# A change to a kernel

A Trainium2 kernel in Tile for eight cores. Each change is traced through the code before it is run; then its result is given, and at the end why.

## The inputs

From the reference program:

~~~python
kernel_name = 'mk_macaron_d1_jaxref_r2_a7ff87'
~~~

The reference program's inputs, by name, type and shape, before any split over the cores:

~~~text
L0_attn_x: bfloat16 [1, 4096, 1024]
L0_attn_W_in: bfloat16 [2048, 1024]
L0_attn_conv_w: bfloat16 [1024, 4]
L0_attn_conv_b: bfloat16 [1024]
L0_attn_W_xproj: bfloat16 [96, 1024]
L0_attn_W_dt: bfloat16 [1024, 64]
L0_attn_b_dt: bfloat16 [1024]
L0_attn_A_log: bfloat16 [1024, 16]
L0_attn_Dskip: bfloat16 [1024]
L0_attn_W_out: bfloat16 [1024, 1024]
L0_ffn_weight: bfloat16 [1024, 1024]
L0_ffn_bias: bfloat16 [1024]
~~~

## The kernel

This version passes the check below. Parts that the changes do not touch are left out, as marked.

~~~python
from contextlib import ExitStack
import concourse.bass as bass
import concourse.tile as tile
from concourse import mybir
from concourse.masks import make_identity
F32 = mybir.dt.float32
BF16 = mybir.dt.bfloat16
F16 = mybir.dt.float16
ALU = mybir.AluOpType
AF = mybir.ActivationFunctionType
AX = mybir.AxisListType
P = 128
D = 1024
KB = D // P
NST = 16
# ... lines 16 to 21 stand in the diff
    ch = ("core_a", "core_b", "hbm")
    return {
        "L0_attn_W_in": (None, ch),
        "L0_attn_W_out": (None, ch),
        "L0_ffn_weight": (None, ch),
        "L0_attn_conv_w": (ch, None),
        "L0_attn_conv_b": (ch,),
        "L0_attn_W_xproj": (None, ch),
        "L0_attn_W_dt": (ch, None),
# ... lines 31 to 34 left out
def kernel(tc, ins, outs):
    nc = tc.nc
    ins = {k: v[tuple(slice(None) for _ in v.shape)] for k, v in ins.items()}
    outs = [o[tuple(slice(None) for _ in o.shape)] for o in outs]
    pid = nc.sync.partition_id()
    x_d = ins["L0_attn_x"].rearrange("a t d -> (a t) d")
    out_d = outs[0].rearrange("a t d -> (a t) d")
    bc_d = [nc.dram_tensor(f"bc_scratch{c}", [96, CT], F16) for c in range(NCH)]
    with ExitStack() as es:
        const = es.enter_context(tc.tile_pool(name="const", bufs=1))
        work = es.enter_context(tc.tile_pool(name="work", bufs=2))
        stage = es.enter_context(tc.tile_pool(name="stage", bufs=4))
        scanp = es.enter_context(tc.tile_pool(name="scanp", bufs=3))
        bcp = es.enter_context(tc.tile_pool(name="bcp", bufs=4))
        psw = es.enter_context(tc.tile_pool(name="psw", bufs=2, space=bass.MemoryType.PSUM))
        psy = es.enter_context(tc.tile_pool(name="psy", bufs=1, space=bass.MemoryType.PSUM))
# ... lines 51 to 57 stand in the diff
        state = {"lock": None, "table": None}
        chosen = {}
        HOP = 0.2
        class Op:
            def __init__(
                self, eng, dur=0.0, deps=(), sets=None, lat=0.0, table=None, lock=None, unlock=None, dma=0.0, pre=0.0,
                post=0.0,
            ):
                self.alts = [(eng, dur, 0.0)] if isinstance(eng, str) else eng
                self.deps, self.sets, self.lat, self.table = deps, sets, lat, table
                self.lock, self.unlock, self.dma, self.pre, self.post = lock, unlock, dma, pre, post
        def Load(dma, deps=(), sets=None):
            return Op("SP", 0.4, deps=deps, sets=sets, dma=dma, pre=0.95, post=0.95)
        class Agent:
            def __init__(self, gen, prio):
                self.gen, self.prio, self.last = gen, prio, 0.0
                self.req = next(gen)
            def best(self):
                r = self.req
                t = self.last if r.deps == () else 0.0
                for d in r.deps:
                    if d not in ev:
                        return None
                    t = max(t, ev[d])
                if r.lock is not None:
                    if state["lock"] is not None:
                        return None
                    t = max(t, land.get(r.lock, 0.0))
                out = None
                for eng, dur, pen in r.alts:
                    d = dur
                    if eng == "ACT" and r.table and r.table != state["table"]:
                        d += 1.3
                    start = max(t, free[eng])
                    key = start + d + pen
                    if out is None or key < out[0]:
                        out = (key, start, d, eng)
                return out
        def run():
            while agents:
                pick = None
                for a in agents:
                    b = a.best()
                    if b is None:
                        continue
                    k = (b[1], a.prio)
                    if pick is None or k < pick[0]:
                        pick = (k, a, b)
# ... lines 106 to 113 stand in the diff
                if r.sets:
                    ev[r.sets] = a.last
                if eng == "ACT" and r.table:
                    state["table"] = r.table
                if r.lock is not None:
                    state["lock"] = a
                if r.unlock:
                    state["lock"] = None
                    land[r.unlock] = a.last
                chosen["eng"] = eng
                try:
                    a.req = next(a.gen)
                except StopIteration:
                    agents.remove(a)
        def collective(shared_outs, bodies, names, stream, dma, shared_ins=(), afters=None, gate=()):
            yield Op("POOL", 0.15, deps=gate, sets=names[0] + "sig", lock=stream, dma=0.02, pre=0.35, post=0.35)
            with tc.collective(
                replica_groups=GROUP, shared_outs=shared_outs, shared_ins=list(shared_ins), sems=len(bodies), stream=stream
            ) as cc:
                for i, (body, name) in enumerate(zip(bodies, names)):
                    deps = (names[0] + "sig",) + ((afters[i],) if afters else ())
                    yield Op(
                        "POOL", 0.12, deps=deps, sets=name, dma=dma[i] if isinstance(dma, tuple) else dma, pre=0.35, post=0.2,
                        unlock=stream if i == len(bodies) - 1 else None,
                    )
                    body(cc, cc.sems[i])
        def send_op(out, in_, **kw):
            def body(cc, sem):
# ... lines 142 to 152 stand in the diff
                afters=afters, gate=gate,
            )
        wfn = bcp.tile([P, KB, P], BF16, name="wfn", tag="cc")
        xt = [stage.tile([P, D], BF16, name="xt") for _ in range(NCH)]
        winn = bcp.tile([P, 2 * KB, P], BF16, name="winn", tag="bb")
        won = bcp.tile([P, KB, P], BF16, name="won", tag="cc")
        w_in = ins["L0_attn_W_in"].rearrange("(b p) i -> p b i", p=P)
        nc.sync.dma_start(wfn[:], ins["L0_ffn_weight"].rearrange("(b p) i -> p b i", p=P))
        nc.sync.dma_start(xt[0][:], x_d[bass.ds(pid * P, P), :])
        nc.sync.dma_start(winn[:, 0:KB, :], w_in[:, 0:KB, :])
        def load_col(name, key, w=1):
            raw = const.tile([P, w], BF16, name=name + "_r")
            src = ins[key]
# ... lines 166 to 170 left out
        for name, key, w in (
            ("cw", "L0_attn_conv_w", 4), ("cb", "L0_attn_conv_b", 1), ("bdt", "L0_attn_b_dt", 1),
            ("alog", "L0_attn_A_log", NST), ("dsk", "L0_attn_Dskip", 1),
        ):
# ... lines 175 to 179 left out
        biasr = const.tile([P, D], BF16, name="biasr")
        nc.gpsimd.memset(biasr[:], 0.0)
        nc.sync.dma_start(biasr[0:1, :], ins["L0_ffn_bias"].unsqueeze(0))
        ident = const.tile([P, P], BF16, name="ident")
# ... lines 184 to 186 left out
        mhalf = const.tile([P, 1], F32, name="mhalf")
# ... lines 188 to 190 left out
        e0 = const.tile([P, P], BF16, name="e0")
# ... lines 192 to 196 left out
        amat = const.tile([P, NST], F32, name="amat")
        cdiag = const.tile([P, 4, P], BF16, name="cdiag")
        ddiag = const.tile([P, P], BF16, name="ddiag")
        cw, cb, bdt, alog, dsk = (cols[k][1] for k in ("cw", "cb", "bdt", "alog", "dsk"))
        wfT = const.tile([P, KB, D], BF16, name="wfT")
        winu = const.tile([P, KB, D], BF16, name="winu")
        winz = const.tile([P, KB, D], BF16, name="winz")
        woutT = const.tile([P, KB, D], BF16, name="woutT")
# ... lines 205 to 208 left out
        sh = const.tile([P, 1], F32, name="sh")
        wsh = {
            "f": work.tile([P, D], BF16, name="wshf", tag="x2", bufs=2),
            "u": work.tile([P, D], BF16, name="wshu", tag="xnTc", bufs=1),
            "z": work.tile([P, D], BF16, name="wshz", tag="yT", bufs=1),
            "o": work.tile([P, D], BF16, name="wsho", tag="yr", bufs=1),
        }
        def scale_chain():
            yield Op("DVE", 0.65, deps=("wfn",), sets="acc0")
            nc.vector.tensor_reduce(
                acc[:, 0:1], wfn[:, 0:4, :], axis=AX.XY, op=ALU.add, apply_absolute_value=True
            )
            yield Op("ACT", 0.6, deps=("wfn",), sets="acc1")
            junk = work.tile([P, 512], BF16, name="junk", tag="uT", bufs=1)
            nc.scalar.activation(
                junk[:], wfn[:, 4:8, :].rearrange("p b i -> p (b i)"), AF.Abs, accum_out=acc[:, 1:2]
            )
        def late_loads():
            yield Load(1.46, deps=("tot",), sets="winzn")
            nc.sync.dma_start(winn[:, KB:, :], w_in[:, KB:, :])
            yield Load(0.8, sets="xt1")
            nc.sync.dma_start(xt[1][:], x_d[bass.ds(pid * P + CT, P), :])
            yield Op("DVE", 0.15, deps=("a0x1n",))
            for t in (won[:, 0, 0:1], xt[2][:, 0:1], xt[3][:, 0:1]):
                nc.vector.memset(t, 0.0)
# ... lines 234 to 241 stand in the diff
            for j in range(KB):
                nc.tensor.transpose(pt[:, j, :], src[:, j, :], ident[:])
            w = KB // nev
            for h in range(nev):
                yield Op("ACT", 0.9 / nev + 0.05, deps=(sets + "pt",), sets=sets + (str(h) if nev > 1 else ""))
                nc.scalar.copy(
                    wsh[key][:, h * w * P : (h + 1) * w * P],
                    pt[:, h * w : (h + 1) * w, :].rearrange("p b i -> p (b i)"),
                )
        def ternarise():
            yield Op("PE", 0.25, deps=("accs",))
            accp = bank("pc")
# ... lines 254 to 256 left out
            yield Op("DVE", 0.6, sets="tot")
            nc.vector.tensor_reduce(sh[:], accp[:, :16], axis=AX.X, op=ALU.add)
            nc.vector.tensor_scalar(nth[:], sh[:], -1.0, -0.5 * W_EPS, ALU.mult, ALU.add)
# ... lines 260 to 264 left out
            for h in range(2):
                sl = slice(h * 4, h * 4 + 4)
# ... lines 267 to 272 left out
                pt = bank("pb", (P, 4, P), BF16)
# ... lines 274 to 277 left out
        def small_consts():
# ... lines 279 to 283 left out
            yield Op("DVE", 1.0)
            nc.vector.tensor_scalar_mul(amat[:], amat[:], -1.0)
            for k in range(4):
                nc.vector.tensor_scalar_mul(cdiag[:, k, :], ident[:], cw[:, k : k + 1])
            nc.vector.tensor_scalar_mul(ddiag[:], ident[:], dsk[:, 0:1])
            yield Op("PE", 0.3)
            pt = bank("pb", (P, P), BF16)
            nc.tensor.transpose(pt[:, :96], wxn[:], ident[:96, :96])
            pt2 = bank("pb", (P, P), BF16)
            nc.tensor.transpose(pt2[:64, :], wdn[:], ident[:])
            yield Op("ACT", 0.4, sets="consts")
            nc.scalar.copy(wxT[:], pt[:, :96])
            nc.scalar.copy(wdT[:64, :], pt2[:64, :])
        def stats_dve(halves, tag, key):
            st = work.tile([P, 2, 6], F32, name="st" + tag)
            for h in range(2):
                nc.vector.bn_stats(st[:, h, :], halves[h])
            mv = work.tile([P, 2], F32, name="mv" + tag)
# ... lines 302 to 357 stand in the diff
            sl = slice(h * 512, h * 512 + 512)
            ps = bank(tag)
            nc.tensor.matmul(ps[:], e0[:], biasr[:, sl], start=True, stop=False)
            nc.tensor.matmul(ps[:], ident[:], src[:, sl], start=False, stop=False)
            for k in range(KB):
                nc.tensor.matmul(ps[:], xnT[:, k, :], wfT[:, k, sl], start=False, stop=(k == KB - 1))
            return ps
        x1nTs, ubufs, zTs, ucs, dts, dtus, yps = {}, {}, {}, {}, {}, {}, {}
        def proj_half(w, x1nT, h, tag):
            ps = bank(tag, (P, 4, P))
            for j in range(4):
                ob = h * 4 + j
                for k in range(KB):
                    nc.tensor.matmul(
                        ps[:, j, :], w[:, k, ob * P : ob * P + P], x1nT[:, k, :], start=(k == 0), stop=(k == KB - 1)
                    )
            return ps
        ln1 = {}
        def ln1_stats():
            for c in range(NCH):
                yield Op("DVE", 1.65, deps=(f"xt{c}",), sets=f"ln1{c}")
                ln1[c] = stats_dve(halves_of(xt[c]), f"l{c}", None)
# ... lines 380 to 386 stand in the diff
            pss = [ffn_half(x1, xnT, 0, "pa")]
            yield Op("PE", 2.9, deps=(k + "xn", "wfT1"), sets=k + "f1")
            pss.append(ffn_half(x1, xnT, 1, "pa"))
            x1nT = yield from evac_norm(
                pss, (k + "f0", k + "f1"), x1, "x1nT", None, F16, True, "x1nT", k + "x1n", "pa"
            )
            x1nTs[c] = x1nT
            uT = work.tile([P, KB, P], F16, name="uT", bufs=1)
            yield Op("PE", 2.6, deps=(k + "x1n", "winu"), sets=k + "u0")
# ... lines 396 to 410 stand in the diff
            yield Op("PE", 2.6, deps=gate + ("winz",) + ((f"c{c - 2}yg",) if c >= 2 else ()), sets=k + "0")
            zps[c] = [proj_half(winz, x1nTs[c], 0, "pa")]
            yield Op("PE", 2.6, sets=k + "1")
            zps[c].append(proj_half(winz, x1nTs[c], 1, "pa"))
            if fin:
                yield Op("ACT", 1.14, table="silu", sets=k)
                silu_z(c)
        def silu_z(c):
            zT = stage.tile([P, KB, P], F16, name="zT", bufs=2)
            zTs[c] = zT
            for h in range(2):
                nc.scalar.activation(zT[:, h * 4 : h * 4 + 4, :], zps[c][h][:], AF.Silu)
        def stage_b(c, with_z=True, gate=()):
            k = f"b{c}"
            yield Op("DVE", 0.1, deps=gate + (f"a{c}ub", "consts"))
            ub = ubufs[c]
            if c == 0:
                nc.vector.memset(ub[:, 0:16], 0.0)
            else:
                nc.vector.tensor_copy(ub[:, 0:16], ubufs[c - 1][:, CT : CT + 16])
            yield Op("PE", 2.2, sets=k + "cv")
            pcv = []
            for h in range(2):
                ps = bank("pb")
                for kk in range(4):
                    o = 13 + kk + h * 512
                    nc.tensor.matmul(ps[:], cdiag[:, kk, :], ub[:, o : o + 512], start=(kk == 0), stop=(kk == 3))
                pcv.append(ps)
            yield Op(
                "ACT", 2.3 if with_z else 1.14, table="silu", deps=(k + "cv",) + ((f"z{c}1",) if with_z else ()),
                sets=k + "silu",
            )
            uc = work.tile([P, CT], F16, name="uc")
            ucs[c] = uc
            for h in range(2):
# ... lines 446 to 461 stand in the diff
                    shd[:], pr[:], remote_sem=sem, reduce="R (S p) f -> S p f", op=ALU.add
                )
                cc.wait_inc(sem, inc, acquire=[shd[:]], acquire_for_writing=[pr[:]])
            xd = work.tile([96, CT], F16, name="xd", bufs=1)
            bcd = bc_d[c][:, :]
            pat = "R p f -> S (R p) f"
            yield from collective(
# ... lines 469 to 475 stand in the diff
            for h in range(2):
                ps = bank("pb")
                nc.tensor.matmul(ps[:], wdT[:], xd[:, h * 512 : h * 512 + 512], start=True, stop=True)
                pds.append(ps)
            yield Op(
                "ACT", 1.14, table="softplus", deps=(k + "pd",) + ((f"da{(c - 1) * NST - 1}",) if c >= 2 else ()),
                sets=k + "dt",
            )
            dt = work.tile([P, CT], F32, name="dt")
            dts[c] = dt
            for h in range(2):
                nc.scalar.activation(dt[:, h * 512 : h * 512 + 512], pds[h][:], AF.Softplus, bias=bdt[:, 0:1])
            yield Op(
                "DVE", 1.14, deps=(k + "dt",) + ((f"b_{(c - 1) * NST - 1}",) if c >= 2 else ()), sets=k + "dtu"
            )
# ... lines 491 to 532 stand in the diff
                for i in range(np_):
                    yield Op(
                        "PE", 5.8 / np_, deps=(k + "xn",) + ((k + f"e{i - 2}",) if i >= 2 else ()), sets=k + f"f{i}"
                    )
# ... lines 537 to 661 stand in the diff
        def start_of(c):
            return (f"s{c * NST}",)
        ev.update(start=0.0, wfn=3.5, xt0=4.4, winun=6.0, cols=7.5)
        free["DMA"] = 6.0
        az = seq(
            stage_a(0), stage_a(1, gate=("b0cv",)), stage_z(0, True), stage_a(2, gate=start_of(0)), stage_z(1, True),
            stage_a(3, gate=start_of(1)), stage_z(2, True), stage_z(3, True),
        )
        bch = seq(
            stage_b(0, False), stage_b(1, False, gate=("b0dtu",)), stage_b(2, False, gate=("y0",)),
            stage_b(3, False, gate=(f"y{NST}",)),
        )
        scale_ag = allgather([accs[:]], [acc[:]], ["accs"], "w", 0.05, afters=["acc1"], gate=("start",))
        wag = allgather(
            [wfT[:, :, 0:512], wfT[:, :, 512:], winu[:], winz[:]],
            [wsh["f"][:, 0:512], wsh["f"][:, 512:], wsh["u"][:], wsh["z"][:]],
            ["wfT0", "wfT1", "winu", "winz"], "w2", (2.95, 2.95, 5.85, 5.85),
            afters=["wshf0", "wshf1", "wshu", "wshz"],
# ... lines 680 to 686 stand in the diff
            (transposed(winn[:, 0:KB, :], "u", "pa", "wshu", ("winun",)), 1),
            (
                seq(
                    transposed(winn[:, KB:, :], "z", "pc", "wshz", ("winzn", "sh")),
                    transposed(won, "o", "pc", "wsho", ("won", "wshz")),
                ),
                3,
            ),
        ):
            agents.append(Agent(gen, prio))
        run()
~~~

## The check

Each version is built for the chip and then run in the instruction-level simulator with its race detector on. The run must end, and the outputs must be finite and agree with the reference within bounds. A version can fail by a data race, a semaphore race, a deadlock, NaN or inf, wrong values, a read of memory that it has not written, or a refusal by the build. The simulator fills memory that was never written with NaN and refuses most reads of bytes that still belong to an earlier tile. Tile gives a tile its slot at its first write; tiles of one tag take their slots in the order in which the code first writes them, while other ready work may be reordered; a deadlock over slots is found when the kernel is built.

## Change 1, to the kernel above

~~~diff
--- before.py
+++ after.py
@@ -16,6 +16,8 @@
 NCH = 4
 CT = 1024
 GROUP = [list(range(8))]
+SEGS = ((0, 0, CT), (1, 0, CT), (2, 0, CT), (3, 0, 512), (3, 512, 512))
+NSEG = len(SEGS)
 LN_EPS = 1e-5
 W_EPS = 1e-10
 def input_shard_spec():
@@ -51,7 +53,7 @@
         es.enter_context(tc.manual_schedule())
         def bank(tag, shape=(P, 512), dtp=F32):
             return psw.tile(list(shape), dtp, name="ps_" + tag, tag=tag)
-        free = {"PE": 0.0, "ACT": 0.0, "DVE": 0.0, "POOL": 0.0, "SP": 0.0, "DMA": 0.0}
+        free = {"PE": 0.0, "ACT": 0.0, "DVE": 0.0, "POOL": 0.0, "SP": 0.0, "DMA": 0.0, "X": 0.0}
         ev = {}
         land = {}
         agents = []
@@ -106,8 +108,10 @@
                 assert pick is not None, [a.req.deps for a in agents]
                 _, a, (_, start, d, eng) = pick
                 r = a.req
-                free[eng] = start + d
-                a.last = start + d + r.lat + HOP
+                a.last = start + d + r.lat
+                if eng != "X":
+                    free[eng] = start + d
+                    a.last += HOP
                 if r.dma:
                     free["DMA"] = max(start + d + r.pre, free["DMA"]) + r.dma
                     a.last = free["DMA"] + r.post + HOP
@@ -142,11 +146,8 @@
                 inc = cc.remote_dma_broadcast_einops(out, in_, remote_sem=sem, **kw)
                 cc.wait_inc(sem, inc, acquire=[out])
             return body
-        def a2a(out, in_, name, stream, after=None):
-            return collective(
-                [out], [send_op(out, in_, rearrange="R P S F -> S P R F")], [name], stream, 0.75,
-                afters=[after] if after else None, gate=(after,) if after else (),
-            )
+        def a2a(out, in_, name, stream, after, gate, dma=0.75, pat="R P S F -> S P R F"):
+            return collective([out], [send_op(out, in_, rearrange=pat)], [name], stream, dma, afters=[after], gate=gate)
         def allgather(outs_, ins_, names, stream, dma, afters=None, gate=()):
             return collective(
                 outs_, [send_op(o, i, repeat="R P F -> S P R F") for o, i in zip(outs_, ins_)], names, stream, dma,
@@ -234,8 +235,16 @@
             yield Load(1.46, sets="won")
             nc.sync.dma_start(won[:], ins["L0_attn_W_out"].rearrange("(b p) i -> p b i", p=P))
             for c in range(2, NCH):
-                yield Load(0.8, sets=f"xt{c}")
-                nc.sync.dma_start(xt[c][:], x_d[bass.ds(pid * P + c * CT, P), :])
+                yield Load(0.8 if c < NCH - 1 else 1.2, sets=f"xt{c}")
+                if c < NCH - 1:
+                    nc.sync.dma_start(xt[c][:], x_d[bass.ds(pid * P + c * CT, P), :])
+                else:
+                    for cs, lo, w in SEGS:
+                        if cs == c:
+                            t = w // 8
+                            nc.sync.dma_start(
+                                xt[c][lo // 8 : lo // 8 + t, :], x_d[bass.ds(pid * t + c * CT + lo, t), :]
+                            )
         def transposed(src, key, tag, sets, deps, nev=1):
             yield Op("PE", 0.9, deps=deps, sets=sets + "pt")
             pt = bank(tag, (P, KB, P), BF16)
@@ -302,56 +311,58 @@
             nc.vector.bn_aggr(mv[:], st[:])
             rs = work.tile([P, 1], F32, name="rs" + tag)
             nc.vector.tensor_scalar(rs[:], mv[:, 1:2], LN_EPS, None, ALU.add)
-            return mv[:, 0:1], rs, 1.0
-        def stats_sums(sq, tag):
-            sm = work.tile([P, 2], F32, name="sm" + tag)
-            nc.vector.tensor_tensor(sm[:], sq[:, 0:2], sq[:, 2:4], ALU.add)
-            nsq = work.tile([P, 1], F32, name="nsq" + tag)
-            nc.vector.tensor_scalar(nsq[:], sm[:, 0:1], -1.0 / (D * D), sm[:, 0:1], ALU.mult, ALU.mult)
-            rs = work.tile([P, 1], F32, name="rs" + tag)
-            nc.vector.scalar_tensor_tensor(rs[:], sm[:, 1:2], LN_EPS, nsq[:], ALU.add, ALU.add)
+            return mv[:, 0:1], rs[:], 1.0
+        def stats_sums(sq, tag, rows):
+            sm = work.tile([P, 2], F32, name="sm" + tag)[:rows, :]
+            nc.vector.tensor_tensor(sm, sq[:, 0:2], sq[:, 2:4], ALU.add)
+            nsq = work.tile([P, 1], F32, name="nsq" + tag)[:rows, :]
+            nc.vector.tensor_scalar(nsq, sm[:, 0:1], -1.0 / (D * D), sm[:, 0:1], ALU.mult, ALU.mult)
+            rs = work.tile([P, 1], F32, name="rs" + tag)[:rows, :]
+            nc.vector.scalar_tensor_tensor(rs, sm[:, 1:2], LN_EPS, nsq, ALU.add, ALU.add)
             return sm[:, 0:1], rs, 1.0 / D
-        def normalise(halves, mean, rs, mdiv, scale_ap, name, dtp, tag, key, xn=None):
+        def normalise(halves, mean, rs, mdiv, scale_ap, name, dtp, tag, key, xn=None, rows=P):
             yield Op("POOL", 0.5, sets=key + "p")
-            nc.gpsimd.tensor_tensor(rs[:], rs[:], mhalf[:], ALU.pow)
+            nc.gpsimd.tensor_tensor(rs, rs, mhalf[:rows, :], ALU.pow)
             yield Op("DVE", 0.5, deps=(key + "p",) + (("sh",) if scale_ap is not None else ()))
             if scale_ap is not None:
-                nc.vector.tensor_scalar(rs[:], rs[:], scale_ap, None, ALU.mult)
-            nm = work.tile([P, 1], F32, name="nm" + tag)
-            nc.vector.tensor_scalar(nm[:], mean, -mdiv, rs[:], ALU.mult, ALU.mult)
+                nc.vector.tensor_scalar(rs, rs, scale_ap[:rows, :], None, ALU.mult)
+            nm = work.tile([P, 1], F32, name="nm" + tag)[:rows, :]
+            nc.vector.tensor_scalar(nm, mean, -mdiv, rs, ALU.mult, ALU.mult)
             if xn is None:
-                xn = work.tile([P, D], dtp, name="xn" + tag, bufs=1)
+                xn = work.tile([P, D], dtp, name="xn" + tag, bufs=1)[:rows, :]
             yield Op([("ACT", 1.33, 0.0), ("DVE", 1.44 if dtp == F16 else 0.7, 1.0)])
             for h in range(2):
                 dst = xn[:, h * 512 : h * 512 + 512]
                 if chosen["eng"] == "ACT":
-                    nc.scalar.activation(dst, halves[h], AF.Identity, bias=nm[:], scale=rs[:])
+                    nc.scalar.activation(dst, halves[h], AF.Identity, bias=nm, scale=rs)
                 else:
-                    nc.vector.tensor_scalar(dst, halves[h], rs[:], nm[:], ALU.mult, ALU.add)
+                    nc.vector.tensor_scalar(dst, halves[h], rs, nm, ALU.mult, ALU.add)
             yield Op("PE", 0.7)
             pt = bank(tag, (P, KB, P), dtp)
             idt = ident if dtp == BF16 else ident16
             for j in range(KB):
-                nc.tensor.transpose(pt[:, j, :], xn[:, j * P : j * P + P], idt[:])
-            yield Op("ACT", 0.9, sets=key)
+                nc.tensor.transpose(pt[:, j, :rows], xn[:, j * P : j * P + P], idt[:rows, :rows])
+            yield Op("ACT", 0.9 if rows == P else 0.5, sets=key)
             xnT = work.tile([P, KB, P], dtp, name=name, bufs=2 if name == "x1nT" else 1)
-            nc.scalar.copy(xnT[:], pt[:])
+            nc.scalar.copy(xnT[:, :, :rows], pt[:, :, :rows])
             return xnT
-        def evac_norm(pss, evs, dst, name, scale_ap, dtp, src_psum, tag, key, ptag):
-            sq = work.tile([P, 4], F32, name="sq" + ptag)
-            xn = work.tile([P, D], dtp, name="xn" + ptag, bufs=1)
+        def evac_norm(pss, evs, dst, name, scale_ap, dtp, src_psum, tag, key, ptag, rows=P):
+            sq = work.tile([P, 4], F32, name="sq" + ptag)[:rows, :]
+            xn = work.tile([P, D], dtp, name="xn" + ptag, bufs=1)[:rows, :]
+            dst = dst[:rows, :]
+            pss = [p[:rows, :] for p in pss]
             for h in range(2):
                 sl = slice(h * 512, h * 512 + 512)
                 yield Op("ACT", 0.5, deps=(evs[h],), sets=key + f"s{h}")
-                nc.scalar.activation(dst[:, sl], pss[h][:], AF.Copy, accum_out=sq[:, 2 * h : 2 * h + 1])
+                nc.scalar.activation(dst[:, sl], pss[h], AF.Copy, accum_out=sq[:, 2 * h : 2 * h + 1])
                 yield Op("ACT", 0.5, sets=key + f"q{h}")
                 nc.scalar.activation(
-                    xn[:, sl], pss[h][:], AF.Square, scale=1.0 / 32.0, accum_out=sq[:, 2 * h + 1 : 2 * h + 2]
+                    xn[:, sl], pss[h], AF.Square, scale=1.0 / 32.0, accum_out=sq[:, 2 * h + 1 : 2 * h + 2]
                 )
             yield Op("DVE", 0.6, deps=(key + "s1", key + "q1"))
-            mean, rs, mdiv = stats_sums(sq, ptag)
-            halves = [p[:] for p in pss] if src_psum else halves_of(dst)
-            return (yield from normalise(halves, mean, rs, mdiv, scale_ap, name, dtp, ptag, key, xn))
+            mean, rs, mdiv = stats_sums(sq, ptag, rows)
+            halves = pss if src_psum else halves_of(dst)
+            return (yield from normalise(halves, mean, rs, mdiv, scale_ap, name, dtp, ptag, key, xn, rows))
         def halves_of(t):
             return [t[:, 0:512], t[:, 512:1024]]
         def ffn_half(src, xnT, h, tag):
@@ -380,7 +391,7 @@
         def stage_a(c, gate=()):
             k = f"a{c}"
             x1 = xt[c]
-            yield Op("POOL", 0.0, deps=gate + (f"ln1{c}",))
+            yield Op("X", 0.0, deps=gate + (f"ln1{c}",))
             mean, rs, mdiv = ln1[c]
             xnT = yield from normalise(halves_of(x1), mean, rs, mdiv, sh[:, 0:1], "xnTa", BF16, "pa", k + "xn")
             yield Op("PE", 2.9, deps=(k + "xn", "wfT0"), sets=k + "f0")
@@ -396,15 +407,34 @@
             p0 = proj_half(winu, x1nT, 0, "pa")
             yield Op("PE", 2.6, deps=(k + "x1n",), sets=k + "u1")
             p1 = proj_half(winu, x1nT, 1, "pa")
-            yield Op("ACT", 0.5, deps=(k + "u0",))
-            nc.scalar.copy(uT[:, 0:4, :], p0[:])
-            yield Op("ACT", 0.5, deps=(k + "u1",), sets=k + "u")
-            nc.scalar.copy(uT[:, 4:8, :], p1[:])
+            def evac():
+                yield Op("ACT", 0.5, deps=(k + "u0",))
+                nc.scalar.copy(uT[:, 0:4, :], p0[:])
+                yield Op("ACT", 0.5, deps=(k + "u1",), sets=k + "u")
+                nc.scalar.copy(uT[:, 4:8, :], p1[:])
+            agents.append(Agent(evac(), 2))
             if c >= 2:
-                yield Op("POOL", 0.0, deps=(k + "u", f"b{c - 1}cv"))
+                yield Op("X", 0.0, deps=(k + "u1", f"b{c - 1}cv"))
             ub = work.tile([P, 16 + CT], F16, name="ub")
             ubufs[c] = ub
-            yield from a2a(ub[:, 16:].rearrange("p (r f) -> p r f", r=8), uT[:], k + "ub", "ub", after=k + "u")
+            segs = [s for s in SEGS if s[0] == c]
+            if len(segs) == 1:
+                yield from a2a(
+                    ub[:, 16:].rearrange("p (r f) -> p r f", r=8), uT[:], k + "ub", "ub", k + "u", (k + "u1",)
+                )
+            else:
+                outs_, bodies = [], []
+                for _, lo, w in segs:
+                    t = w // 8
+                    o = ub[:, 16 + lo : 16 + lo + w].rearrange("p (r f) -> p r f", r=8)
+                    outs_.append(o)
+                    bodies.append(
+                        send_op(o, uT[:, :, lo // 8 : lo // 8 + t], rearrange="R P S F -> S P R F")
+                    )
+                names = [k + f"ub_{i}" for i in range(len(segs) - 1)] + [k + "ub"]
+                yield from collective(
+                    outs_, bodies, names, "ub", 0.5, afters=[k + "u"] * len(segs), gate=(k + "u1",)
+                )
         zps = {}
         def stage_z(c, fin, gate=()):
             k = f"z{c}"
@@ -446,16 +476,18 @@
                 nc.scalar.activation(uc[:, h * 512 : h * 512 + 512], pcv[h][:], AF.Silu, bias=cb[:, 0:1])
             if with_z:
                 silu_z(c)
-            yield Op("PE", 0.6)
+            yield Op("PE", 0.6, sets=k + "px")
             pxs = []
             for h in range(2):
                 ps = bank("pb")
                 nc.tensor.matmul(ps[:96, :], wxT[:], uc[:, h * 512 : h * 512 + 512], start=True, stop=True)
                 pxs.append(ps)
-            yield Op("ACT", 1.0, sets=k + "pr")
             pr = work.tile([96, CT], F16, name="pr", bufs=1)
-            for h in range(2):
-                nc.scalar.copy(pr[:, h * 512 : h * 512 + 512], pxs[h][:96, :])
+            def evac():
+                yield Op("ACT", 1.0, deps=(k + "px",), sets=k + "pr")
+                for h in range(2):
+                    nc.scalar.copy(pr[:, h * 512 : h * 512 + 512], pxs[h][:96, :])
+            agents.append(Agent(evac(), 0))
             shd = work.tile([12, CT], F16, name="shd", bufs=1)
             def rs_body(cc, sem):
                 inc = cc.remote_dma_broadcast_einops(
@@ -469,7 +501,7 @@
                 [shd[:], xd[:], bcd],
                 [rs_body, send_op(xd[:], shd[:], repeat=pat), send_op(bcd, shd[:], repeat=pat)],
                 [k + "rs", k + "agx", k + "ag"], "rs", (1.1, 0.55, 0.55), shared_ins=[pr[:]],
-                afters=[k + "pr", k + "rs", k + "rs"],
+                afters=[k + "pr", k + "rs", k + "rs"], gate=(k + "silu",),
             )
             yield Op("PE", 0.6, deps=(k + "agx",), sets=k + "pd")
             pds = []
@@ -491,42 +523,51 @@
             dtu = work.tile([P, CT], BF16, name="dtu")
             nc.vector.tensor_tensor(dtu[:], uc[:], dt[:], ALU.mult)
             dtus[c] = dtu
-        def stage_c(c):
-            k = f"c{c}"
-            yield Op("ACT", 1.0, deps=(f"y{c * NST + NST - 1}",), sets=k + "y")
-            py = yps[c]
+        def stage_c(g):
+            c, lo, w_seg = SEGS[g]
+            k = f"c{g}"
+            T, t0 = w_seg // 8, lo // 8
             yT = work.tile([P, CT], BF16, name="yT", tag="yT", bufs=1)
-            for h in range(2):
-                nc.scalar.copy(yT[:, h * 512 : h * 512 + 512], py[:, h * 512 : h * 512 + 512])
-            yr = work.tile([P, 8, P], BF16, name="yr", tag="yr", bufs=1)
-            yield from a2a(yr[:], yT[:].rearrange("p (s f) -> p s f", s=8), k + "a2a", "yr")
-            yield Op("DVE", 0.7, deps=(k + "a2a", f"z{c}"), sets=k + "yg")
-            nc.vector.tensor_tensor(yr[:], yr[:], zTs[c][:], ALU.mult)
+            def evac():
+                yield Op("ACT", w_seg / 1024.0, deps=(f"y{g * NST + NST - 1}",), sets=k + "y")
+                for o in range(0, w_seg, 512):
+                    nc.scalar.copy(yT[:, o : o + 512], yps[g][:, lo + o : lo + o + 512])
+            yield Op("X", 0.0, deps=(f"s{g * NST + NST - 1}",) + ((f"c{g - 1}yg",) if g else ()))
+            agents.append(Agent(evac(), 1))
+            yr = work.tile([P, 8, P], BF16, name="yr", tag="yr", bufs=1)[:, :, :T]
+            yield from a2a(
+                yr, yT[:, :w_seg].rearrange("p (s f) -> p s f", s=8), k + "a2a", "yr", k + "y",
+                (f"s{g * NST + NST - 1}",) + ((f"c{g - 1}o1",) if g else ()),
+                dma=0.75 if T == P else 0.5,
+            )
+            yield Op("DVE", 0.7 if T == P else 0.4, deps=(k + "a2a", f"z{c}"), sets=k + "yg")
+            nc.vector.tensor_tensor(yr, yr, zTs[c][:, :, t0 : t0 + T], ALU.mult)
             pss = []
             for h in range(2):
                 sl = slice(h * 512, h * 512 + 512)
                 yield Op(
-                    "PE", 2.7, deps=(k + "yg", "woutT") + ((f"c{c - 2}g3",) if c >= 2 else ()), sets=k + f"o{h}"
+                    "PE", 2.7, deps=(k + "yg", "woutT") + ((f"c{g - 2}g3",) if g >= 2 else ())
+                    + ((f"c{g - 1}e3",) if g else ()), sets=k + f"o{h}",
                 )
                 ps = bank("pc")
-                nc.tensor.matmul(ps[:], ident[:], xt[c][:, sl], start=True, stop=False)
+                nc.tensor.matmul(ps[:T, :], ident[:, t0 : t0 + T], xt[c][:, sl], start=True, stop=False)
                 for kk in range(KB):
-                    nc.tensor.matmul(ps[:], yr[:, kk, :], woutT[:, kk, sl], start=False, stop=(kk == KB - 1))
+                    nc.tensor.matmul(ps[:T, :], yr[:, kk, :], woutT[:, kk, sl], start=False, stop=(kk == KB - 1))
                 pss.append(ps)
-            x2 = work.tile([P, D], BF16, name="x2", tag="x2", bufs=2)
+            x2 = work.tile([P, D], BF16, name="x2", tag="x2", bufs=2)[:T, :]
             xnT = yield from evac_norm(
-                pss, (k + "o0", k + "o1"), x2, "xnTc", sh[:, 0:1], BF16, False, "xnTc", k + "xn", "pc"
-            )
-            last = c == NCH - 1
+                pss, (k + "o0", k + "o1"), x2, "xnTc", sh[:, 0:1], BF16, False, "xnTc", k + "xn", "pc", T
+            )
+            last = g == NSEG - 1
             np_ = 4
             w = D // np_
             def ffn_part(i):
                 sl = slice(i * w, i * w + w)
-                ps = bank("pc")
-                nc.tensor.matmul(ps[:, :w], e0[:], biasr[:, sl], start=True, stop=False)
-                nc.tensor.matmul(ps[:, :w], ident[:], x2[:, sl], start=False, stop=False)
+                ps = bank("pc")[:T, :w]
+                nc.tensor.matmul(ps, e0[:, :T], biasr[:, sl], start=True, stop=False)
+                nc.tensor.matmul(ps, ident[:T, :T], x2[:, sl], start=False, stop=False)
                 for kk in range(KB):
-                    nc.tensor.matmul(ps[:, :w], xnT[:, kk, :], wfT[:, kk, sl], start=False, stop=(kk == KB - 1))
+                    nc.tensor.matmul(ps, xnT[:, kk, :T], wfT[:, kk, sl], start=False, stop=(kk == KB - 1))
                 return ps
             def chain():
                 pf = {}
@@ -537,125 +578,151 @@
                     pf[i] = ffn_part(i)
                     if i >= 1:
                         yield Op("ACT", 1.0 / np_ + 0.1, deps=(k + f"f{i - 1}",), sets=k + f"e{i - 1}")
-                        nc.scalar.copy(x2[:, (i - 1) * w : i * w], pf[i - 1][:, :w])
+                        nc.scalar.copy(x2[:, (i - 1) * w : i * w], pf[i - 1])
                 yield Op("ACT", 1.0 / np_ + 0.1, deps=(k + f"f{np_ - 1}",), sets=k + f"e{np_ - 1}")
-                nc.scalar.copy(x2[:, D - w : D], pf[np_ - 1][:, :w])
+                nc.scalar.copy(x2[:, D - w : D], pf[np_ - 1])
             def store(i, og):
+                base = c * CT + lo
                 nc.sync.dma_start(
-                    out_d[c * CT : c * CT + CT, i * w : i * w + w].rearrange("(r p) f -> p r f", p=P), og[:]
+                    out_d[base : base + w_seg, i * w : i * w + w].rearrange("(r p) f -> p r f", p=T), og
                 )
             if last:
-                ogs = [bcp.tile([P, 8, w], BF16, name="ogl", tag="bb" if i % 2 else "cc") for i in range(np_)]
+                ogs = [
+                    bcp.tile([P, 8, w], BF16, name="ogl", tag="bb" if i % 2 else "cc")[:T, :, :] for i in range(np_)
+                ]
                 agents.append(Agent(chain(), 1))
                 names = [k + f"g{i}" for i in range(np_)]
                 ag = allgather(
-                    [o[:] for o in ogs], [x2[:, i * w : i * w + w] for i in range(np_)], names, "og", 1.5,
+                    ogs, [x2[:, i * w : i * w + w] for i in range(np_)], names, "og", 1.5 * T / P,
                     afters=[k + f"e{i}" for i in range(np_)], gate=(k + "xn",),
                 )
                 def stores():
                     for i in range(np_):
-                        yield Load(1.6, deps=(names[i],))
+                        yield Load(1.6 * T / P, deps=(names[i],))
                         store(i, ogs[i])
                 agents.append(Agent(stores(), 1))
                 yield from ag
             else:
                 def outputs():
                     for i in range(0, np_, 2):
-                        prev = f"c{c}st{i - 1}" if i else (f"c{c - 1}st{np_ - 1}" if c else None)
-                        yield Op("POOL", 0.0, deps=(k + f"e{i + 1}",) + ((prev,) if prev else ()))
-                        ogs = [work.tile([P, 8, w], BF16, name="og", bufs=2) for _ in range(2)]
+                        prev = f"c{g}st{i - 1}" if i else (f"c{g - 1}st{np_ - 1}" if g else None)
+                        yield Op("X", 0.0, deps=(k + f"e{i + 1}",) + ((prev,) if prev else ()))
+                        ogs = [work.tile([P, 8, w], BF16, name="og", bufs=2)[:T, :, :] for _ in range(2)]
                         yield from allgather(
-                            [og[:] for og in ogs], [x2[:, j * w : j * w + w] for j in (i, i + 1)],
-                            [k + f"g{i}", k + f"g{i + 1}"], "og", 1.5, afters=[k + f"e{i}", k + f"e{i + 1}"],
+                            ogs, [x2[:, j * w : j * w + w] for j in (i, i + 1)],
+                            [k + f"g{i}", k + f"g{i + 1}"], "og", 1.5 * T / P, afters=[k + f"e{i}", k + f"e{i + 1}"],
                             gate=(k + f"e{i + 1}",),
                         )
                         for j in range(2):
-                            yield Load(1.6, deps=(k + f"g{i + j}",), sets=k + f"st{i + j}")
+                            yield Load(1.6 * T / P, deps=(k + f"g{i + j}",), sets=k + f"st{i + j}")
                             store(i + j, ogs[j])
                 agents.append(Agent(chain(), 1))
                 agents.append(Agent(outputs(), 1))
         bbs, ccs, das, bs, hcs, hhs, hstate = {}, {}, {}, {}, {}, {}, {}
-        NG = NCH * NST
+        NG = NSEG * NST
+        NDA, NB, NHH, NHC = 4, 4, 3, 3
+        def unit(g):
+            c, lo, w = SEGS[g // NST]
+            return c, g % NST, slice(lo, lo + w), w
+        groups, group_of = [], {}
+        for sg, (_, _, w_) in enumerate(SEGS):
+            per = 2 * CT // w_
+            for n_ in range(0, NST, per):
+                for m_ in range(per):
+                    group_of[sg * NST + n_ + m_] = (len(groups), m_)
+                groups.append((sg, n_, per))
         def loads_agent():
-            for q in range(NG // 2):
-                c, n = q // 8, q % 8 * 2
+            for q, (sg, n, per) in enumerate(groups):
+                c, lo, w = SEGS[sg]
                 deps = (f"b{c}ag",)
-                ahead = (f"s{2 * q - 5}",) if q >= 3 else ()
-                yield Load(1.6, deps=deps + ahead + ((f"b_{2 * q - 7}",) if q >= 4 else ()), sets=f"bb{q}")
-                bb = bcp.tile([P, 2, CT], F16, name="bb", tag="bb")
-                nc.sync.dma_start(bb[:], bc_d[c][64 + n : 66 + n, :].partition_broadcast(P))
-                bbs[q] = bb
-                yield Load(1.6, deps=deps + ahead + ((f"hc{2 * q - 7}",) if q >= 4 else ()), sets=f"cc{q}")
-                cc = bcp.tile([P, 2, CT], F16, name="cc", tag="cc")
-                nc.sync.dma_start(cc[:], bc_d[c][80 + n : 82 + n, :].partition_broadcast(P))
-                ccs[q] = cc
-        NDA, NB, NHH, NHC = 4, 4, 3, 3
+                old = groups[q - 4] if q >= 4 else None
+                last_use = old[0] * NST + old[1] + old[2] - 1 if old else None
+                ahead = (f"s{sg * NST + n - 5}",) if q >= 3 else ()
+                for rows, name, tag, use, store in ((64, "bb", "bb", "b_", bbs), (80, "cc", "cc", "hc", ccs)):
+                    yield Load(1.6, deps=deps + ahead + ((f"{use}{last_use}",) if old else ()), sets=f"{name}{q}")
+                    t = bcp.tile([P, 2 * CT], F16, name=name, tag=tag)[:].rearrange("p (m w) -> p m w", w=w)
+                    nc.sync.dma_start(t, bc_d[c][rows + n : rows + n + per, lo : lo + w].partition_broadcast(P))
+                    store[q] = t
         def da_agent():
             for g in range(NG):
-                c, n = g // NST, g % NST
+                c, n, sl, w = unit(g)
                 yield Op(
-                    "ACT", 1.04, deps=(f"b{c}dt",) + ((f"s{g - NDA}",) if g >= NDA else ()), table="exp", sets=f"da{g}"
-                )
-                da = scanp.tile([P, CT], F32, name="da", bufs=NDA)
-                nc.scalar.activation(da[:], dts[c][:], AF.Exp, scale=amat[:, n : n + 1])
+                    "ACT", 0.2 + 0.84 * w / CT, deps=(f"b{c}dt",) + ((f"s{g - NDA}",) if g >= NDA else ()),
+                    table="exp", sets=f"da{g}",
+                )
+                da = scanp.tile([P, CT], F32, name="da", bufs=NDA)[:, :w]
+                nc.scalar.activation(da, dts[c][:, sl], AF.Exp, scale=amat[:, n : n + 1])
                 das[g] = da
         def b_agent():
             for g in range(NG):
-                c, n = g // NST, g % NST
+                c, n, sl, w = unit(g)
+                q, m = group_of[g]
                 yield Op(
-                    [("POOL", 2.13, 0.0), ("DVE", 0.6, 2.0)],
-                    deps=(f"b{c}dtu", f"bb{g // 2}") + ((f"s{g - NB}",) if g >= NB else ()), sets=f"b_{g}",
+                    [("POOL", 0.05 + 2.08 * w / CT, 0.0), ("DVE", 0.07 + 0.53 * w / CT, 2.0 * w / CT)],
+                    deps=(f"b{c}dtu", f"bb{q}") + ((f"s{g - NB}",) if g >= NB else ()), sets=f"b_{g}",
                 )
                 eng = nc.gpsimd if chosen["eng"] == "POOL" else nc.vector
-                b = scanp.tile([P, CT], BF16, name="b", bufs=NB)
-                eng.tensor_tensor(b[:], dtus[c][:], bbs[g // 2][:, n % 2, :], ALU.mult)
+                b = scanp.tile([P, CT], BF16, name="b", bufs=NB)[:, :w]
+                eng.tensor_tensor(b, dtus[c][:, sl], bbs[q][:, m, :], ALU.mult)
                 bs[g] = b
         def s_agent():
             for g in range(NG):
-                c, n = g // NST, g % NST
+                c, n, sl, w = unit(g)
+                sg = g // NST
                 yield Op(
-                    "DVE", 2.26, deps=(f"da{g}", f"b_{g}")
+                    "DVE", 0.13 + 2.13 * w / CT, deps=(f"da{g}", f"b_{g}")
                     + ((f"hc{g - NHH}",) if g >= NHH else ())
                     + ((f"hs{min(g - NHH, NG - NST - 1)}",) if g >= NHH else ())
                     + ((f"hs{g - NST}",) if g >= NST else ()),
                     sets=f"s{g}",
                 )
-                if n == 0 and c < NCH - 1:
-                    hstate[c] = work.tile([P, NST], F32, name="hs")
-                hh = scanp.tile([P, CT], BF16, name="hh", bufs=NHH)
-                init = 0.0 if c == 0 else hstate[c - 1][:, n : n + 1]
-                nc.vector.tensor_tensor_scan(hh[:], das.pop(g)[:], bs.pop(g)[:], init, ALU.mult, ALU.add)
+                if n == 0 and sg < NSEG - 1:
+                    hstate[sg] = work.tile([P, NST], F32, name="hs")
+                hh = scanp.tile([P, CT], BF16, name="hh", bufs=NHH)[:, :w]
+                init = 0.0 if sg == 0 else hstate[sg - 1][:, n : n + 1]
+                nc.vector.tensor_tensor_scan(hh, das.pop(g), bs.pop(g), init, ALU.mult, ALU.add)
                 hcs[g] = hh
                 hhs[g] = hh
         def hs_agent():
             for g in range(NG - NST):
-                c, n = g // NST, g % NST
+                c, n, sl, w = unit(g)
                 yield Op("ACT", 0.15, deps=(f"s{g}",), sets=f"hs{g}")
-                nc.scalar.copy(hstate[c][:, n : n + 1], hhs.pop(g)[:, CT - 1 : CT])
+                nc.scalar.copy(hstate[g // NST][:, n : n + 1], hhs.pop(g)[:, w - 1 : w])
         def hc_agent():
             for g in range(NG):
-                c, n = g // NST, g % NST
+                c, n, sl, w = unit(g)
+                q, m = group_of[g]
                 yield Op(
-                    "POOL", 2.08, deps=(f"s{g}", f"cc{g // 2}") + ((f"y{g - NHC}",) if g >= NHC else ()), sets=f"hc{g}"
+                    "POOL", 2.08 * w / CT, deps=(f"s{g}", f"cc{q}") + ((f"y{g - NHC}",) if g >= NHC else ()),
+                    sets=f"hc{g}",
                 )
                 hh = hcs[g]
-                hc = scanp.tile([P, CT], BF16, name="hc", bufs=NHC)
-                nc.gpsimd.tensor_tensor(hc[:], hh[:], ccs[g // 2][:, n % 2, :], ALU.mult)
+                hc = scanp.tile([P, CT], BF16, name="hc", bufs=NHC)[:, :w]
+                nc.gpsimd.tensor_tensor(hc, hh, ccs[q][:, m, :], ALU.mult)
                 hcs[g] = hc
         def y_agent():
             for g in range(NG):
-                c, n = g // NST, g % NST
-                yield Op("PE", 0.6, deps=(f"hc{g}",) + ((f"c{c - 1}y",) if n == 0 and c else ()), sets=f"y{g}")
+                c, n, sl, w = unit(g)
+                sg = g // NST
+                yield Op(
+                    "PE", 0.6 * w / CT,
+                    deps=(f"hc{g}",) + ((f"c{sg - 1}y",) if n == 0 and sg and sl.start == 0 else ()), sets=f"y{g}",
+                )
                 if n == 0:
-                    py = psy.tile([P, CT], F32, name="py")
-                    yps[c] = py
-                    for h in range(2):
-                        sl = slice(h * 512, h * 512 + 512)
-                        nc.tensor.matmul(py[:, sl], ddiag[:], ucs[c][:, sl], start=True, stop=False)
+                    if sl.start == 0:
+                        py = psy.tile([P, CT], F32, name="py")
+                    else:
+                        py = yps[sg - 1]
+                    yps[sg] = py
+                    for o in range(sl.start, sl.stop, 512):
+                        so = slice(o, o + 512)
+                        nc.tensor.matmul(py[:, so], ddiag[:], ucs[c][:, so], start=True, stop=False)
                 hc = hcs.pop(g)
-                for h in range(2):
-                    sl = slice(h * 512, h * 512 + 512)
-                    nc.tensor.matmul(yps[c][:, sl], ident[:], hc[:, sl], start=False, stop=(n == NST - 1))
+                for o in range(0, w, 512):
+                    so = slice(sl.start + o, sl.start + o + 512)
+                    nc.tensor.matmul(
+                        yps[sg][:, so], ident[:], hc[:, o : o + 512], start=False, stop=(n == NST - 1)
+                    )
         def seq(*gens):
             for g in gens:
                 yield from g
@@ -680,7 +747,7 @@
         )
         wag_o = allgather([woutT[:]], [wsh["o"][:]], ["woutT"], "w2", 5.85, afters=["wsho"], gate=("a1ub", "wsho"))
         for gen, prio in (
-            (bch, 0), (seq(*(stage_c(c) for c in range(NCH))), 1), (az, 2), (s_agent(), 3), (hc_agent(), 4),
+            (bch, 0), (seq(*(stage_c(g) for g in range(NSEG))), 1), (az, 2), (s_agent(), 3), (hc_agent(), 4),
             (b_agent(), 5), (da_agent(), 6), (y_agent(), 7), (loads_agent(), 8), (seq(scale_ag, wag, wag_o), -1),
             (seq(scale_chain(), ternarise(), small_consts()), -2), (late_loads(), 3), (ln1_stats(), 2),
             (hs_agent(), -3),
~~~

### Trace

1. Hunks in order.
- `SEGS` adds five segments; chunk 3 becomes (3,0,512) and (3,512,512).
- `free` gains "X", a scheduling engine with no HOP.
- `a2a` takes an explicit `after` and `gate`, so the signal may precede the data.
- `xt[3]` loads as two row blocks of 64.
- `stats_sums`, `normalise` and `evac_norm` take `rows`.
- `stage_a`: the uT copies go to an `evac` agent, and chunk 3 sends twice into ub.
- `stage_b`: the pr copies go to an `evac` agent; the rs collective gets `gate=(k + "silu",)` and keeps `shared_ins=[pr[:]]`.
- `stage_c` runs per segment (yT, yr, x2, xnTc, tag pc, og/ogl).
- Scan agents, `groups` and py run per segment.

2. Do the tokens of chunk 3 line up? `xt[c][lo // 8 : lo // 8 + t, :]` with t=64 takes DRAM rows pid*64+3072+lo. Rows 0..63 are the first half and 64..127 the second. The ub send reads `uT[:, :, 0:64]` into `ub[:, 16:528]` viewed as 8x64, then `uT[:, :, 64:128]` into `ub[:, 528:1040]`. Column 16+lo+r*64+f is token lo+r*64+f, matching the load. The return path sends `yT[:, :512]` as 8x64; `zTs[c][:, :, t0:t0+T]` and `ident[:, t0:t0+T]` pick the same 64 rows. The store uses base c*1024+lo with p=64. The map is consistent.

3. Are the partial operands legal? Transposes use `idt[:64,:64]` with xn of 64 rows and write `pt[:, j, :64]`: even runs of 2-byte elements at starts j*256 bytes. `ps[:T]` starts at partition 0 with 512 or 256 fp32 columns, within one bank. `e0[:, :T]` gives a 64-row bias. `scale_ap[:rows]`, `mhalf[:rows]` and `rs` agree in rows. Nothing reads rows 64..127 of the partial x2 or xn. Closed.

4. Can py collide? py is 4096 bytes, two banks. Segment 3 writes columns 0..511, bank 0. Segment 4 reuses `yps[sg - 1]`, columns 512..1023, bank 1, opening with `start=True`. The segment 3 evacuation reads `py[:, 0:512]` while y64 writes bank 1. These are different banks, which the Trainium skill's PSUM page says do not collide. y48 has sl.start 0, so it requires c2y before py takes the old slot. Closed.

5. Are the loads and scan indices right? Groups: three segments of eight groups with per=2, then two of four with per=4, 32 in all. q=24 is (3,0,4) and reads rows 64..67, columns 0..511; its four `m` slices serve g=48..51. Its old group is q=20=(2,8,2), so last_use=41. q=31=(4,12,4) has old q=27=(3,12,4), last_use 63. A tile is 2048 fp16, unchanged. State: g=64 uses hstate[3][:,0], written by hs48 from column w-1=511, and s64 depends on hs48. `min(g-3, 63)` bounds the tail. The indices hold.

6. Slots under the early gates: yT's next `evac` is only appended after `c{g-1}yg`, and yr's signal needs `c{g-1}o1`. For ub at c=2, `b1cv` follows both the conv of chunk 0 and the tail copy `ubufs[0][:, CT:CT+16]`. The ub signal now fires on u1, with uT unwritten, but uT is only a local source; its body waits for `k + "u"`. Does the held lock block its own producer? The uT copies need only u0/u1, and y needs hc and cc, which need no lock. No cycle there.

7. The rs collective differs: pr is in `shared_ins`, not only a source. Old order: the Op setting "pr", two copies, then the collective in the same generator. Its signal had deps () and so started from that agent's `last`, after the copies. New order for chunk 0: `Op("PE", 0.6, sets="b0px")`, the matmuls, `pr = work.tile(...)` with no write, `agents.append(Agent(evac(), 0))`, then the POOL signal Op gated on b0silu.

8. Which goes first? Let b0silu be at time t. The px Op starts at t or later, so b0px is at least t+0.6+0.2 and evac cannot start before t+0.8. The signal's start is max(t, free POOL). In chunk 0, b_agent and hc_agent have no work, since b0dtu does not exist yet. The lock is free unless a stream is mid-flight: wag's body for winu precedes a0u0, winz may be later, and a1 needs b0cv plus a long stage_a. With the lock and POOL free, the signal is picked, and `with tc.collective(... shared_ins=[pr[:]] ...)` is entered before any `nc.scalar.copy(pr...)`. The gate itself contains nothing that requires pr.

9. Does a peer read pr? The body is `remote_dma_broadcast_einops(shd[:], pr[:], remote_sem=sem, reduce="R (S p) f -> S p f", op=ALU.add)` followed by `acquire=[shd[:]], acquire_for_writing=[pr[:]]`. The sum over R of eight cores lands in the 12-row shd. Receiving the increments frees the local pr for writing, which fits peers that have read it. The allgathers, whose inputs are sent by their own core, name no shared_ins. The printed lines therefore indicate that a peer's DMA reads this core's pr, licensed by the entry signal.

10. What orders a peer's read after this core's copies? `afters=[k + "pr", ...]` delays only when this core emits its own body. A peer that has finished its own pr and has this core's early signal may issue its reduce. The ACT copies here come after the signal, and their completion is announced to nobody before the read. Same-core dependencies do not order a peer's DMA with this ACT write. The Trainium skill's DMA page makes the completion semaphore the author's ordering; no such wait connects these two accesses. The builder's handling of a shared input with no earlier write is not printed.

11. Later chunks: c=1..3 take a fresh pr tile in the same slot. POOL is busy with products of about 2 µs, so evac may win there, but nothing forces it. Chunk 0 is the exposed trip.

12. Weighing: segments, banks, slots and shapes close. The remaining fault is the pr share opened before pr is written, most likely in chunk 0, leaving remote reads and local ACT writes of one SBUF tile unordered. If a peer runs ahead, it reads bytes that this core has not yet written. The forecast is a data race on pr, with doubt because the entry semantics of `shared_ins` are inferred from use.

Verdict before the run: it fails with a data race (chance of passing: 40 in 100).

### Result

The version failed with a data race.

~~~text
concourse.bass_interp.WorkerRaceCondition: Worker process crashed during simulation: 1 (exit code 1), 2 (exit code 1), 3 (exit code 1), 4 (exit code 1), 5 (exit code 1), 6 (exit code 1), 7 (exit code 1), 8 (exit code 1)
Worker 1 raised bass_rust.RaceCondition: Multi-core race on pr_490: prior op issued by core 0, current op issued by core 3 (detected on core 0)
READ(pr_490) without proper synchronization with prior op WRITE(pr_490) which is core 0 Activation instruction #25, but this READ is only synchronized with core 0 Activation instructions through #20.
Prior Instruction I-498 : ACT TensorCopy wait:S[PE_88]>=152 out=[dt.float16@pr_490_set:[[1024, 96], [1, 512]]] in=[dt.float32@ps_pb_486_set:[[512, 96], [1, 512]]]  update:S[Activation_88]++1 layer=timed_kernel
Current Instruction I-511 :  PL RemoteDMABroadcastHostgenTriggerAnt wait:S[monotonic_252]>=R[Pool_monotonic_252_cnt] out=[dt.float16@shd_491_set:[[1024, 12], [1, 1024]]] in=[dt.float16@pr_490_set:[[1024, 96], [1, 1024]]] contiguous_bytes=1024 remote_sem=107 remote_sem_name=collective_6_88 local_sem_update=SyncUpdate(sync_type='semaphore', id=123, ant_name='DMAHOSTGEN2_88', update_mode='sem-add-imm', update_value=16, update_reg=None) src_stride_d=3145728 src_stride_i=262144 src_stride_j=1024 dst_stride_s=0 dst_stride_i=262144 dst_stride_j=1024 dim_i=12 dim_j=2 dst_shared=False cce=1 cce_dtype=7 [cut]
Prior Instruction Traceback:
File "kernel.py", line 764, in kernel
run()
File "kernel.py", line 129, in run
a.req = next(a.gen)
File "kernel.py", line 489, in evac
nc.scalar.copy(pr[:, h * 512 : h * 512 + 512], pxs[h][:96, :])
Current Instruction Traceback:
File "kernel.py", line 764, in tile_own_3d
~~~

## Trying a fix

Steps 7 to 10 name this fault. Core 0's Activation #25 (I-498) writes pr_490; I-511, issued by core 3, reads it, synchronized only through #20. The line `gate=(k + "silu",)` lets the entry signal precede that copy. The signal must follow both copies, for every chunk.

~~~diff
--- before.py
+++ after.py
@@ -502,5 +502,5 @@
                 [rs_body, send_op(xd[:], shd[:], repeat=pat), send_op(bcd, shd[:], repeat=pat)],
                 [k + "rs", k + "agx", k + "ag"], "rs", (1.1, 0.55, 0.55), shared_ins=[pr[:]],
-                afters=[k + "pr", k + "rs", k + "rs"], gate=(k + "silu",),
+                afters=[k + "pr", k + "rs", k + "rs"], gate=(k + "pr",),
             )
             yield Op("PE", 0.6, deps=(k + "agx",), sets=k + "pd")
~~~

Picking the `k + "pr"` Op resumes `evac` at once, so both copies are in the program before the collective opens and its signal covers them. `evac` needs only `px`, never the lock, so no cycle arises. The early ub and yr signals belong to pushes, whose sources stay local. The remaining risk is a hidden fault in the segmented tail, such as the shared yr slot or the 64-row sends, which the first run stopped before reaching. Chance of passing: 80 in 100.

The patched version passed the check.

The run confirms that gating the signal on `k + "pr"` ends the race, and that the segmented tail has no fault that this check finds; no chip ran the patched version. The patch cures the fault and adds no order beyond what the peers' reads need. It gives up the rs signal's overlap with the px matmuls and the copies of `pr`. The separate `evac` agents and the early ub and yr gates stay, and no other place needs mending.

## Why change 1 failed

A source that peers read must be written before the signal that lets them read: a broadcast with `reduce=` pulls from all eight cores' sources. Before the change, one generator made both copies and then opened the collective.

No run shown here has stale bytes, and no run on a chip is printed; but in the failing version nothing orders a peer's pull after these copies, so a core that lags its peers can have old bytes of `pr` read.

The trace in hindsight. The forecast was right. Steps 7 to 10 decided it, and they hold. Step 9 rested on inference for `shared_ins`, and the message bears it out: a peer's DMA reads this core's `pr`. A broadcast with `reduce=` is indeed a read of the peers' sources, and its `remote_sem` counts the peers' reads of this core's source. Step 6's early gates drew no report: the patched version keeps the `u1` and `s` gates and passed. Step 11 calls chunk 0 the exposed trip; the patched gate orders the later chunks as well. Recounted: 32 groups, last_use 41 and 63, and the px delay of 0.8 all hold.

To carry over. When a collective's ready signal is moved earlier, check each shared buffer by direction: a source that peers pull under `reduce=` must be fully written before the signal that lets them read it, and a dependency on this core's own pull does not replace that.
